# A change to a kernel

A Trainium2 kernel in Tile for eight cores. Each change is traced through the code before it is run; then its result is given, and at the end why.

## The inputs

From the reference program:

~~~python
kernel_name = 'mk_seq_postln_d1_jaxref_r4_e78b05'
~~~

The reference program's inputs, by name, type and shape, before any split over the cores:

~~~text
L0_attn_x: bfloat16 [2, 4096, 256]
L0_attn_w_q: bfloat16 [256, 256]
L0_attn_w_k: bfloat16 [256, 256]
L0_attn_w_v: bfloat16 [256, 256]
L0_attn_g_q: bfloat16 [16]
L0_attn_g_k: bfloat16 [16]
L0_attn_w_o: bfloat16 [256, 256]
L0_attn_b_o: bfloat16 [256]
L0_attn_gamma: bfloat16 [256]
L0_attn_beta: bfloat16 [256]
L0_ffn_w_gate: bfloat16 [704, 256]
L0_ffn_w_up: bfloat16 [704, 256]
L0_ffn_w_down: bfloat16 [256, 704]
~~~

## The kernel

This version passes the check below. Lines that stand in the diff are not repeated here, as marked.

~~~python
# ... lines 1 to 5 stand in the diff
I32 = mybir.dt.int32
# ... lines 7 to 24 stand in the diff
        mp = es.enter_context(tc.sbuf_pool(name="mod", bufs=6))
# ... lines 26 to 114 stand in the diff
        wdT = cp.tile([128, 6, 256], B, name="wdT")
        late = {}
        def rsqrt(dst, src, n, tag):
            t1 = wk.tile([128, n], F, name="rs1", tag="rs1" + tag)
            t2 = wk.tile([128, n], F, name="rs2", tag="rs2" + tag)
            V.tensor_scalar(t1[:].bitcast(I32), src.bitcast(I32), 1, None, ALU.logical_shift_right)
            V.tensor_scalar(t1[:].bitcast(I32), t1[:].bitcast(I32), -1.0, float(0x5F3759DF), ALU.mult, ALU.add)
            for it in range(3):
                V.tensor_tensor(t2[:], t1[:], t1[:], ALU.mult)
                V.scalar_tensor_tensor(t2[:], t2[:], -0.5, src, ALU.mult, ALU.mult)
                V.scalar_tensor_tensor(dst if it == 2 else t1[:], t2[:], 1.5, t1[:], ALU.add, ALU.mult)
        def ln_stats(src, n, tag):
            st = wk.tile([128, n, 6], F, name="st", tag="st" + tag)
            mv = wk.tile([128, n, 2], F, name="mv", tag="mv" + tag)
            for i in range(n):
# ... lines 130 to 146 stand in the diff
            V.tensor_reduce(am[:], g3(src), axis=AX.X, op=ALU.max, apply_absolute_value=True)
# ... lines 148 to 262 stand in the diff
                    r = 128 if i < 5 else 64
# ... lines 264 to 312 stand in the diff
                T.transpose(ph[0:r, i, :], hq[:, 128 * i : 128 * i + r], idb[:])
# ... lines 314 to 404 stand in the diff
~~~

## The check

Each version is built for the chip and then run in the instruction-level simulator with its race detector on. The run must end, and the outputs must be finite and agree with the reference within bounds. A version can fail by a data race, a semaphore race, a deadlock, NaN or inf, wrong values, a read of memory that it has not written, or a refusal by the build. The simulator fills memory that was never written with NaN and refuses most reads of bytes that still belong to an earlier tile. Tile gives a tile its slot at its first write; tiles of one tag take their slots in the order in which the code first writes them, while other ready work may be reordered; a deadlock over slots is found when the kernel is built.

## Change 1, to the kernel above

~~~diff
--- before.py
+++ after.py
@@ -1,5 +1,6 @@
 import concourse.bass as bass
 from concourse import mybir
+from contextlib import ExitStack
 F = mybir.dt.float32
 B = mybir.dt.bfloat16
 H = mybir.dt.float16
@@ -7,18 +8,83 @@
 ACTF = mybir.ActivationFunctionType
 ALU = mybir.AluOpType
 AX = mybir.AxisListType
+ET = mybir.EngineType
 SHARP = 15.0
 THR = 0.27
 NT = 32
-NG = 44
+MAGIC = 1.5 * 2.0**22
+CHUNKS = ((0, 512), (512, 384), (896, 128))
+SEGS = 4
+class Sched:
+    def __init__(self):
+        self.now = 0.0
+        self.free = dict(dve=0.0, pool=0.0, pe=0.0, act=0.0)
+        self.pm = [0.0, 0.0]
+        self.tasks = []
+        self.limit = dict(proj=2, quant=2)
+    def add(self, gen, kind=None):
+        self.tasks.append([gen, 0.0, 0, kind])
+        return self.tasks[-1]
+    def live(self):
+        seen = {}
+        for t in list(self.tasks):
+            seen[t[3]] = seen.get(t[3], 0) + 1
+            if seen[t[3]] <= self.limit.get(t[3], 1):
+                yield t
+    def _issue(self, t):
+        need = t[2]
+        start = max(self.now, t[1])
+        try:
+            chain, nxt = next(t[0])
+        except StopIteration:
+            self.tasks.remove(t)
+            return
+        if need:
+            start = max(start, self.pm[0])
+        for e, c in chain:
+            start = max(start, self.free[e]) + c
+            self.free[e] = start
+            start += 0.15
+        if need:
+            self.pm.pop(0)
+            self.pm.append(start)
+        t[1] = start
+        t[2] = nxt
+    def step(self, dt, act=True):
+        lim = 1.0
+        n = 0
+        progress = True
+        while progress and n < 4:
+            progress = False
+            for t in self.live():
+                if t[1] > self.now + 0.1:
+                    continue
+                if t[2] and self.pm[0] > self.now + 0.1:
+                    continue
+                if self.free["dve"] > self.now + lim or self.free["pe"] > self.now + 0.5:
+                    break
+                self._issue(t)
+                n += 1
+                progress = True
+                break
+        self.now += dt
+        self.free["pe"] = max(self.free["pe"], self.now)
+    def drain(self, until=None):
+        while self.tasks and (until is None or until in self.tasks):
+            best = None
+            for t in self.live():
+                r = max(t[1], self.pm[0] if t[2] else 0.0)
+                r = max(r, self.now)
+                if best is None or r < best[0] - 1e-9:
+                    best = (r, t)
+            self.now = max(self.now, best[0])
+            self._issue(best[1])
 def input_shard_spec():
     return {"L0_attn_x": ("core_a", None, None)}
 def kernel(tc, ins, outs):
     nc = tc.nc
-    x = ins["L0_attn_x"]
     out = outs[0]
     V, S, G, T = nc.vector, nc.scalar, nc.gpsimd, nc.tensor
-    from contextlib import ExitStack
     with ExitStack() as es:
         cp = es.enter_context(tc.sbuf_pool(name="const", bufs=1))
         wk = es.enter_context(tc.sbuf_pool(name="work", bufs=2))
@@ -26,89 +92,103 @@
         psS = es.enter_context(tc.psum_pool(name="psS", bufs=2))
         psA = es.enter_context(tc.psum_pool(name="psA", bufs=2))
         psM = es.enter_context(tc.psum_pool(name="psM", bufs=2))
-        pid = nc.sync.partition_id()
-        xo = cp.tile([128, 8, 256], B, name="xo")
-        xs = x[0, :, :]
-        for c in range(2):
-            nc.sync.dma_start(
-                out=xo[:, 4 * c : 4 * c + 4, :],
-                in_=xs[bass.ds((pid % 4) * 1024 + 512 * c, 512), :].rearrange("(t p) d -> p t d", p=128),
-            )
+        es.enter_context(tc.manual_schedule(engines={ET.PE, ET.Activation, ET.DVE, ET.Pool, ET.SP}))
+        xs = ins["L0_attn_x"][0, :, :]
         xb = cp.tile([128, NT, 256], B, name="xb", tag="big")
-        xsv = xs.rearrange("(t p) d -> p t d", p=128)
         wraw = cp.tile([128, 3, 2, 256], B, name="wraw")
-        for i, n in enumerate(("q", "k", "v")):
-            nc.scalar.dma_start(out=wraw[:, i], in_=ins["L0_attn_w_" + n][:, :].rearrange("(k p) n -> p k n", p=128))
-        for b in range(8):
-            nc.sync.dma_start(out=xb[:, 4 * b : 4 * b + 4, :], in_=xsv[:, 4 * b : 4 * b + 4, :])
         gam = cp.tile([128, 2], B, name="gam")
         bet = cp.tile([128, 2], B, name="bet")
-        nc.scalar.dma_start(out=gam[:], in_=ins["L0_attn_gamma"][:].rearrange("(k p) -> p k", p=128))
-        nc.scalar.dma_start(out=bet[:], in_=ins["L0_attn_beta"][:].rearrange("(k p) -> p k", p=128))
-        gqk = cp.tile([128, 2], B, name="gqk")
-        for h in range(8):
-            nc.gpsimd.dma_start(out=gqk[16 * h : 16 * h + 16, 0:1], in_=ins["L0_attn_g_q"][:].unsqueeze(1))
-            nc.gpsimd.dma_start(out=gqk[16 * h : 16 * h + 16, 1:2], in_=ins["L0_attn_g_k"][:].unsqueeze(1))
+        grow = cp.tile([128, 2, 16], B, name="grow")
+        bo = cp.tile([128, 256], B, name="bo")
         wo = cp.tile([128, 4, 256], B, name="wo")
-        V.memset(wo[:], 0.0)
-        wov = ins["L0_attn_w_o"][:, :].rearrange("(b j e d) n -> j d b e n", b=2, j=4, e=2, d=16)
-        for j in range(4):
-            for b in range(2):
-                nc.scalar.dma_start(out=wo[32 * j : 32 * j + 16, 2 * b : 2 * b + 2, :], in_=wov[j, :, b])
-        bo = cp.tile([128, 256], B, name="bo")
-        nc.scalar.dma_start(out=bo[:], in_=ins["L0_attn_b_o"][:].unsqueeze(0).to_broadcast((128, 256)))
         wgr = cp.tile([128, 2, 6, 256], B, name="wgr", tag="s8")
         wdr = cp.tile([128, 2, 704], B, name="wdr")
-        G.memset(wgr[64:128, :, 5, :], 0.0)
-        for i, n in enumerate(("gate", "up")):
-            w = ins["L0_ffn_w_" + n]
-            nc.gpsimd.dma_start(out=wgr[:, i, 0:5, :], in_=w[0:640, :].rearrange("(t p) d -> p t d", p=128))
-            nc.gpsimd.dma_start(out=wgr[0:64, i, 5, :], in_=w[640:704, :])
-        nc.gpsimd.dma_start(out=wdr[:], in_=ins["L0_ffn_w_down"][:, :].rearrange("(t p) d -> p t d", p=128))
+        xo = cp.tile([128, 8, 256], B, name="xo")
+        def load_xb(b, eng):
+            eng.dma_start(out=xb[:, 4 * b : 4 * b + 4, :], in_=xs[512 * b : 512 * b + 512, :].rearrange("(p t) d -> p t d", t=4))
+        def load_w(i, n, eng):
+            eng.dma_start(out=wraw[:, i], in_=ins["L0_attn_w_" + n][:, :].rearrange("(k p) n -> p k n", p=128))
+        load_xb(0, S)
+        load_w(1, "k", S)
+        S.dma_start(out=gam[:], in_=ins["L0_attn_gamma"][:].rearrange("(k p) -> p k", p=128))
+        S.dma_start(out=bet[:], in_=ins["L0_attn_beta"][:].rearrange("(k p) -> p k", p=128))
+        load_w(0, "q", S)
+        load_w(2, "v", S)
+        for i, n in enumerate(("q", "k")):
+            S.dma_start(out=grow[:, i, :], in_=ins["L0_attn_g_" + n][:].unsqueeze(0).to_broadcast((128, 16)))
+        pid = nc.sync.partition_id()
+        def load_xo(q0, nq, eng):
+            nt = nq // 128
+            eng.dma_start(
+                out=xo[:, q0 // 128 : q0 // 128 + nt, :],
+                in_=xs[bass.ds((pid % 4) * 1024 + q0, nq), :].rearrange("(p t) d -> p t d", t=nt),
+            )
+        load_xo(*CHUNKS[0], nc.sync)
+        for b in range(1, 8):
+            load_xb(b, nc.sync)
+        wov = ins["L0_attn_w_o"][:, :].rearrange("(b j e d) n -> j d b e n", b=2, j=4, e=2, d=16)
+        for c in CHUNKS[1:]:
+            load_xo(*c, nc.sync)
+        nc.sync.dma_start(out=bo[:], in_=ins["L0_attn_b_o"][:].unsqueeze(0).to_broadcast((128, 256)))
         idf = cp.tile([128, 128], F, name="idf")
         G.memset(idf[:], 0.0)
         G.affine_select(out=idf[:], in_=idf[:], compare_op=ALU.not_equal, fill=1.0, base=0, pattern=[[-1, 128]], channel_multiplier=1)
+        bm = cp.tile([128, 8], F, name="bm")
+        G.memset(bm[:], 1.0)
+        G.affine_select(out=bm[:], in_=bm[:], compare_op=ALU.is_ge, fill=0.0, base=0, pattern=[[-16, 8]], channel_multiplier=1)
+        G.affine_select(out=bm[:], in_=bm[:], compare_op=ALU.is_ge, fill=0.0, base=15, pattern=[[16, 8]], channel_multiplier=-1)
         idb = cp.tile([128, 128], B, name="idb")
         idh = cp.tile([128, 128], H, name="idh")
         V.tensor_copy(idb[:], idf[:])
         V.tensor_copy(idh[:], idf[:])
-        bm = cp.tile([128, 8], F, name="bm")
-        G.memset(bm[:], 1.0)
-        G.affine_select(out=bm[:], in_=bm[:], compare_op=ALU.is_ge, fill=0.0, base=0, pattern=[[-16, 8]], channel_multiplier=1)
-        G.affine_select(out=bm[:], in_=bm[:], compare_op=ALU.is_ge, fill=0.0, base=15, pattern=[[16, 8]], channel_multiplier=-1)
-        gqf = cp.tile([128, 2], F, name="gqf")
-        V.tensor_copy(gqf[:], gqk[:])
+        Vp = cp.tile([128, NT, 16, 32], B, name="Vp")
+        for t in range(8):
+            G.memset(Vp[:, 4 * t : 4 * t + 4, :, 16:32].bitcast(F) if False else Vp[:, 4 * t : 4 * t + 4, :, 16:32], 0.0)
+        G.memset(wo[:], 0.0)
+        G.memset(wgr[64:128, :, 5, :], 0.0)
+        for j in range(4):
+            for b in range(2):
+                nc.sync.dma_start(out=wo[32 * j : 32 * j + 16, 2 * b : 2 * b + 2, :], in_=wov[j, :, b])
+        for i, n in enumerate(("gate", "up")):
+            w = ins["L0_ffn_w_" + n]
+            nc.sync.dma_start(out=wgr[:, i, 0:5, :], in_=w[0:640, :].rearrange("(t p) d -> p t d", p=128))
+            nc.sync.dma_start(out=wgr[0:64, i, 5, :], in_=w[640:704, :])
+        nc.sync.dma_start(out=wdr[:], in_=ins["L0_ffn_w_down"][:, :].rearrange("(t p) d -> p t d", p=128))
+        mk = cp.tile([128, 2], F, name="mk")
+        gamf = cp.tile([128, 2], F, name="gamf")
+        wqk = cp.tile([128, 2, 2, 256], B, name="wqk")
+        betb = cp.tile([128, 2, 128], B, name="betb")
+        bias = cp.tile([128, 2, 256], F, name="bias")
         Gk = cp.tile([128, 8], H, name="Gk")
-        V.tensor_scalar(Gk[:], bm[:], gqf[:, 1:2], None, ALU.mult)
-        gqm = cp.tile([128, 8], F, name="gqm")
-        V.tensor_scalar(gqm[:], bm[:], gqf[:, 0:1], None, ALU.mult)
         Gq = cp.tile([128, 2, 4, 32], H, name="Gq")
-        mk = cp.tile([128, 2], F, name="mk")
-        for e in range(2):
-            src = gqm[:].rearrange("p (j e) -> p j e", e=2)[:, :, e : e + 1]
-            V.tensor_copy(Gq[:, e], src.to_broadcast((128, 4, 32)))
-            V.tensor_reduce(mk[:, e : e + 1], bm[:].rearrange("p (j e) -> p j e", e=2)[:, :, e], axis=AX.X, op=ALU.add)
-        ebias = cp.tile([128, 1], F, name="ebias")
-        V.memset(ebias[:], -2.0 * SHARP * THR)
-        gamf = cp.tile([128, 2], F, name="gamf")
-        V.tensor_copy(gamf[:], gam[:])
-        wqk = cp.tile([128, 2, 2, 256], B, name="wqk")
-        for i in range(2):
+        def consts1():
+            V.tensor_copy(gamf[:], gam[:])
+            for i in (1, 0):
+                for k in range(2):
+                    V.tensor_scalar(wqk[:, i, k, :], wraw[:, i, k, :], gamf[:, k : k + 1], None, ALU.mult)
             for k in range(2):
-                V.tensor_scalar(wqk[:, i, k, :], wraw[:, i, k, :], gamf[:, k : k + 1], None, ALU.mult)
-        betb = cp.tile([128, 2, 128], B, name="betb")
-        for k in range(2):
-            V.tensor_copy(betb[:, k, :], bet[:, k : k + 1].to_broadcast((128, 128)))
-        bias = cp.tile([128, 2, 256], F, name="bias")
-        pb = psM.tile([128, 512], F, name="pm", tag="pm")
-        for i in range(2):
-            for k in range(2):
-                T.matmul(pb[:, 256 * i : 256 * i + 256], lhsT=betb[:, k, :], rhs=wraw[:, i, k, :], start=(k == 0), stop=(k == 1))
-        V.tensor_copy(bias[:], pb[:].rearrange("p (i n) -> p i n", i=2))
+                V.tensor_copy(betb[:, k, :], bet[:, k : k + 1].to_broadcast((128, 128)))
+            pb = psM.tile([128, 512], F, name="pm", tag="pm")
+            for i in (1, 0):
+                for k in range(2):
+                    T.matmul(pb[:, 256 * i : 256 * i + 256], lhsT=betb[:, k, :], rhs=wraw[:, i, k, :], start=(k == 0), stop=(k == 1))
+            V.tensor_copy(bias[:], pb[:].rearrange("p (i n) -> p i n", i=2))
+            for e in range(2):
+                V.tensor_reduce(mk[:, e : e + 1], bm[:].rearrange("p (j e) -> p j e", e=2)[:, :, e], axis=AX.X, op=ALU.add)
+            m16 = wk.tile([128, 16], F, name="m16", tag="m16")
+            V.tensor_reduce(m16[:], idf[:].rearrange("p (h d) -> p d h", h=8), axis=AX.X, op=ALU.add)
+            gqf = cp.tile([128, 2], F, name="gqf")
+            for i in range(2):
+                g1 = wk.tile([128, 16], F, name="g1", tag="g1")
+                V.tensor_tensor(g1[:], grow[:, i, :], m16[:], ALU.mult)
+                V.tensor_reduce(gqf[:, i : i + 1], g1[:], axis=AX.X, op=ALU.add)
+            V.tensor_scalar(Gk[:], bm[:], gqf[:, 1:2], None, ALU.mult)
+            gqm = cp.tile([128, 8], F, name="gqm")
+            V.tensor_scalar(gqm[:], bm[:], gqf[:, 0:1], None, ALU.mult)
+            for e in range(2):
+                src = gqm[:].rearrange("p (j e) -> p j e", e=2)[:, :, e : e + 1]
+                V.tensor_copy(Gq[:, e], src.to_broadcast((128, 4, 32)))
         kT = cp.tile([128, 2, 4096], H, name="kT")
-        Vp = cp.tile([128, NT, 16, 32], B, name="Vp")
-        for t in range(4):
-            G.memset(Vp[:, 8 * t : 8 * t + 8, :, 16:32], 0.0)
         qm = cp.tile([128, 2, 2, 1024], H, name="qm")
         gq = cp.tile([128, 4, 1024], B, name="gq")
         wgT = cp.tile([128, 2, 2, 704], B, name="wgT")
@@ -130,17 +210,18 @@
                 V.bn_stats(st[:, i, :], src[i])
             for i in range(n):
                 V.bn_aggr(mv[:, i, :], st[:, i, :])
+            return mv
+        def ln_rstd(mv, n, tag):
             ve = wk.tile([128, n], F, name="ve", tag="ve" + tag)
             V.tensor_scalar(ve[:], mv[:, :, 1], 1e-5, None, ALU.add)
             rs = wk.tile([128, n], F, name="rstd", tag="rstd" + tag)
             rsqrt(rs[:], ve[:], n, "ln" + tag)
-            return mv, rs
-        MAGIC = 1.5 * 2.0**22
-        def quant(dst, src, ng, tag):
+            return rs
+        def quant(dst, src, ng):
             n = ng * 16
-            am = wk.tile([128, ng], F, name="am", tag="am" + tag)
-            sc = wk.tile([128, ng], F, name="scl", tag="scl" + tag)
-            inv = wk.tile([128, ng], F, name="inv", tag="inv" + tag)
+            am = wk.tile([128, ng], F, name="am", tag="am")
+            sc = wk.tile([128, ng], F, name="scl", tag="scl")
+            inv = wk.tile([128, ng], F, name="inv", tag="inv")
             a = wk.tile([128, n], F, name="qa", tag="qa")
             p = wk.tile([128, n], F, name="qp", tag="qp")
             g3 = lambda ap: ap.rearrange("p (g k) -> p g k", k=16)
@@ -148,115 +229,128 @@
             V.tensor_scalar(sc[:], am[:], (1.0 + 2.0**-22) / 6.0, 1e-12, ALU.mult, ALU.max)
             V.reciprocal(inv[:], sc[:])
             V.tensor_tensor(g3(a[:]), g3(src), inv[:].unsqueeze(2).to_broadcast((128, ng, 16)), ALU.mult)
+            u = n / 960.0
+            yield [("dve", 2 * u + 0.3 + ng * 0.0084)], 0
             V.tensor_scalar(p[:].bitcast(I32), a[:].bitcast(I32), 0x7F800000, None, ALU.bitwise_and)
             V.tensor_scalar(p[:], p[:], 1.0, MAGIC, ALU.max, ALU.mult)
             V.tensor_tensor(a[:], a[:], p[:], ALU.add)
+            yield [("dve", 2 * u + 0.3)], 0
             V.tensor_tensor(a[:], a[:], p[:], ALU.subtract)
             V.tensor_tensor(g3(dst), g3(a[:]), sc[:].unsqueeze(2).to_broadcast((128, ng, 16)), ALU.mult)
-        def proj_block(src, is_q, b4):
-            mv, rs = ln_stats([src[:, i, :] for i in range(4)], 4, "p")
+            yield [("dve", 2 * u + 0.2)], 0
+        def transpose_in(src, nt, tagp):
+            pz = psM.tile([128, 2, 512], B, name="pz", tag="pm")
+            for i in range(nt):
+                for k in range(2):
+                    T.transpose(pz[:, k, 128 * i : 128 * i + 128], src[:, i, 128 * k : 128 * k + 128], idb[:])
+            zT = wk.tile([128, 2, 512], B, name="zT", tag=tagp)
+            V.tensor_copy(zT[:, :, : 128 * nt], pz[:, :, : 128 * nt])
+            return zT
+        def proj(src, nt, is_q, tok0, fast=False):
+            n = 128 * nt
+            mv = ln_stats([src[:, i, :] for i in range(nt)], nt, "p")
+            yield [("dve", 0.42 * nt)], 0
+            rs = ln_rstd(mv, nt, "p")
             z = wk.tile([128, 4, 256], B, name="z", tag="z")
-            for i in range(4):
+            for i in range(nt):
                 V.tensor_scalar(z[:, i, :], src[:, i, :], mv[:, i, 0:1], rs[:, i : i + 1], ALU.subtract, ALU.mult)
-            yield
-            pz = psM.tile([128, 2, 512], B, name="pz", tag="pm")
-            for i in range(4):
-                for k in range(2):
-                    T.transpose(pz[:, k, 128 * i : 128 * i + 128], z[:, i, 128 * k : 128 * k + 128], idb[:])
-            zT = wk.tile([128, 2, 512], B, name="zT", tag="zT")
-            V.tensor_copy(zT[:], pz[:])
-            yield
+            yield [("dve", 1.2 + 0.27 * nt)], 1
+            zT = transpose_in(z, nt, "zT")
+            yield [("pe", 0.11 * nt), ("dve", 0.12 + 0.13 * nt)], 0 if is_q else 1
             if not is_q:
-                px = psM.tile([128, 2, 512], B, name="px", tag="pm")
-                for i in range(4):
+                xT = transpose_in(src, nt, "xT")
+                yield [("pe", 0.11 * nt), ("dve", 0.12 + 0.13 * nt)], 1
+            w = 0 if is_q else 1
+            for b in range(2):
+                cs = slice(128 * b, 128 * b + 128)
+                pk = psM.tile([128, 4, 128], F, name="pk", tag="pm")
+                for i in range(nt):
                     for k in range(2):
-                        T.transpose(px[:, k, 128 * i : 128 * i + 128], src[:, i, 128 * k : 128 * k + 128], idb[:])
-                xT = wk.tile([128, 2, 512], B, name="xT", tag="xT")
-                V.tensor_copy(xT[:], px[:])
-                yield
-            w = 0 if is_q else 1
-            kb = wk.tile([128, 4, 256], F, name="kb", tag="kb")
-            for hf in range(2):
-                pk = psM.tile([128, 2, 256], F, name="pk", tag="pm")
-                for i in range(2):
-                    for k in range(2):
-                        T.matmul(pk[:, i, :], lhsT=zT[:, k, 256 * hf + 128 * i : 256 * hf + 128 * i + 128], rhs=wqk[:, w, k, :], start=(k == 0), stop=(k == 1))
-                V.tensor_tensor(kb[:, 2 * hf : 2 * hf + 2, :], pk[:], bias[:, w : w + 1, :].to_broadcast((128, 2, 256)), ALU.add)
-                yield
-            sq = wk.tile([128, 4, 256], F, name="sq", tag="sq", bufs=1)
-            G.tensor_tensor(sq[:], kb[:], kb[:], ALU.mult)
-            yield
-            n2 = wk.tile([128, 64], F, name="n2", tag="n2")
-            V.tensor_reduce(n2[:], sq[:].rearrange("p t (h d) -> p (t h) d", d=16), axis=AX.X, op=ALU.add)
-            V.tensor_scalar(n2[:], n2[:], 1e-24, None, ALU.max)
-            rn = wk.tile([128, 64], F, name="rn", tag="rn")
-            rsqrt(rn[:], n2[:], 64, "n")
-            yield
-            kh = wk.tile([128, 4, 256], H, name="kh", tag="kh")
-            G.tensor_tensor(kh[:].rearrange("p t (h d) -> p (t h) d", d=16), kb[:].rearrange("p t (h d) -> p (t h) d", d=16), rn[:].unsqueeze(2).to_broadcast((128, 64, 16)), ALU.mult)
-            yield
-            pt = psM.tile([128, 2, 512], H, name="pt", tag="pm")
-            for i in range(4):
-                for k in range(2):
-                    T.transpose(pt[:, k, 128 * i : 128 * i + 128], kh[:, i, 128 * k : 128 * k + 128], idh[:])
-            tok = slice(512 * b4, 512 * b4 + 512)
-            if not is_q:
-                V.tensor_copy(kT[:, :, tok], pt[:])
-                yield
-                pg = psM.tile([128, 4, 16], F, name="pg", tag="pm")
-                for i in range(4):
-                    for b in range(2):
-                        T.matmul(pg[:, i, 8 * b : 8 * b + 8], lhsT=kT[:, b, 512 * b4 + 128 * i : 512 * b4 + 128 * i + 128], rhs=Gk[:], start=True, stop=True)
-                gk = wk.tile([128, 4, 16], F, name="gk", tag="gk")
-                S.activation(gk[:], pg[:], ACTF.Sigmoid)
-                V.tensor_scalar(gk[:], gk[:], 0.75, 0.25, ALU.mult, ALU.add)
-                yield
-                for hf in range(2):
-                    pv = psM.tile([128, 2, 256], F, name="pv", tag="pm")
-                    for i in range(2):
+                        T.matmul(pk[:, i, :], lhsT=zT[:, k, 128 * i : 128 * i + 128], rhs=wqk[:, w, k, cs], start=(k == 0), stop=(k == 1))
+                kb = wk.tile([128, 4, 128], F, name="kb", tag="kb")
+                V.tensor_tensor(kb[:, :nt], pk[:, :nt], bias[:, w : w + 1, cs].to_broadcast((128, nt, 128)), ALU.add)
+                yield [("pe", 0.11 * nt), ("dve", 0.12 + 0.14 * nt)], 0
+                sq = wk.tile([128, 4, 128], F, name="sq", tag="sq")
+                if fast:
+                    S.activation(sq[:, :nt], kb[:, :nt], ACTF.Square)
+                    yield [("act", 0.2 + 0.11 * nt)], 0
+                else:
+                    G.tensor_tensor(sq[:, :nt], kb[:, :nt], kb[:, :nt], ALU.mult)
+                    yield [("pool", 0.1 + 0.29 * nt)], 0
+                n2 = wk.tile([128, 32], F, name="n2", tag="n2")
+                rn = wk.tile([128, 32], F, name="rn", tag="rn")
+                nh = 8 * nt
+                hd = lambda ap: ap.rearrange("p t (h d) -> p (t h) d", d=16)
+                V.tensor_reduce(n2[:, :nh], hd(sq[:, :nt]), axis=AX.X, op=ALU.add)
+                V.tensor_scalar(n2[:, :nh], n2[:, :nh], 1e-24, None, ALU.max)
+                rsqrt(rn[:, :nh], n2[:, :nh], nh, "n")
+                yield [("dve", 0.06 + 0.14 * nt + 1.3)], 0
+                kh = wk.tile([128, 4, 128], H, name="kh", tag="kh")
+                eng = V if fast else G
+                eng.tensor_tensor(hd(kh[:, :nt]), hd(kb[:, :nt]), rn[:, :nh].unsqueeze(2).to_broadcast((128, nh, 16)), ALU.mult)
+                yield ([("dve", 0.1 + 0.14 * nt)] if fast else [("pool", 0.1 + 0.29 * nt)]), 1
+                pt = psM.tile([128, 512], H, name="pt", tag="pm")
+                for i in range(nt):
+                    T.transpose(pt[:, 128 * i : 128 * i + 128], kh[:, i, :], idh[:])
+                if is_q:
+                    for e in range(2):
+                        V.tensor_scalar(qm[:, b, e, tok0 : tok0 + n], pt[:, :n], mk[:, e : e + 1], None, ALU.mult)
+                    yield [("pe", 0.06 * nt), ("dve", 0.25 + 0.28 * nt)], 1 if b == 0 else 0
+                else:
+                    V.tensor_copy(kT[:, b, tok0 : tok0 + n], pt[:, :n])
+                    yield [("pe", 0.06 * nt), ("dve", 0.12 + 0.07 * nt)], 1
+                    pg = psM.tile([128, 4, 8], F, name="pg", tag="pm")
+                    for i in range(nt):
+                        T.matmul(pg[:, i, :], lhsT=kT[:, b, tok0 + 128 * i : tok0 + 128 * i + 128], rhs=Gk[:], start=True, stop=True)
+                    gk = wk.tile([128, 4, 8], F, name="gk", tag="gk")
+                    S.activation(gk[:, :nt], pg[:, :nt], ACTF.Sigmoid)
+                    V.tensor_scalar(gk[:, :nt], gk[:, :nt], 0.75, 0.25, ALU.mult, ALU.add)
+                    yield [("pe", 0.03 * nt), ("act", 0.2), ("dve", 0.1)], 1
+                    pv = psM.tile([128, 4, 128], F, name="pv", tag="pm")
+                    for i in range(nt):
                         for k in range(2):
-                            T.matmul(pv[:, i, :], lhsT=xT[:, k, 256 * hf + 128 * i : 256 * hf + 128 * i + 128], rhs=wraw[:, 2, k, :], start=(k == 0), stop=(k == 1))
-                    t0 = 4 * b4 + 2 * hf
-                    for i in range(2):
-                        V.tensor_tensor(
-                            Vp[:, t0 + i, :, 0:16],
-                            pv[:, i, :].rearrange("p (h d) -> p h d", d=16),
-                            gk[:, 2 * hf + i, :].unsqueeze(2).to_broadcast((128, 16, 16)),
-                            ALU.mult,
-                        )
-                    yield
-            else:
-                qh = wk.tile([128, 2, 512], H, name="qh", tag="qh")
-                V.tensor_copy(qh[:], pt[:])
+                            T.matmul(pv[:, i, :], lhsT=xT[:, k, 128 * i : 128 * i + 128], rhs=wraw[:, 2, k, cs], start=(k == 0), stop=(k == 1))
+                    t0 = tok0 // 128
+                    V.tensor_tensor(
+                        Vp[:, t0 : t0 + nt, 8 * b : 8 * b + 8, 0:16],
+                        pv[:, :nt].rearrange("p t (h d) -> p t h d", d=16),
+                        gk[:, :nt].unsqueeze(3).to_broadcast((128, nt, 8, 16)),
+                        ALU.mult,
+                    )
+                    done.add((tok0 // 512, b))
+                    yield [("pe", 0.11 * nt), ("dve", 0.12 + 0.14 * nt)], 1 if b == 0 else 0
+        done = set()
+        def gateq(q0, nq):
+            yield [], 1
+            for b in range(2):
                 for e in range(2):
-                    V.tensor_scalar(qm[:, :, e, tok], qh[:], mk[:, e : e + 1], None, ALU.mult)
-                yield
-                for b in range(2):
-                    for e in range(2):
-                        pg = psM.tile([128, 512], F, name="pgq", tag="pm")
-                        T.matmul(pg[:], lhsT=Gq[:, e].rearrange("p j d -> p (j d)"), rhs=qh[:, b, :], start=True, stop=True)
-                        sg = wk.tile([128, 512], F, name="sg", tag="sg")
-                        S.activation(sg[:], pg[:], ACTF.Sigmoid)
-                        V.tensor_scalar(gq[:, 2 * b + e, tok], sg[:], 0.75, 0.25, ALU.mult, ALU.add)
-                        yield
+                    pg = psM.tile([128, 512], F, name="pgq", tag="pm")
+                    T.matmul(pg[:, :nq], lhsT=Gq[:, e].rearrange("p j d -> p (j d)"), rhs=qm[:, b, e, q0 : q0 + nq], start=True, stop=True)
+                    sg = wk.tile([128, 512], F, name="sg", tag="sg")
+                    S.activation(sg[:, :nq], pg[:, :nq], ACTF.Sigmoid)
+                    V.tensor_scalar(gq[:, 2 * b + e, q0 : q0 + nq], sg[:, :nq], 0.75, 0.25, ALU.mult, ALU.add)
+                    yield [("pe", 0.25), ("act", 0.5), ("dve", 0.4)], 1
+            done.add(("gq", q0))
+        def seq(*gens):
+            for g in gens:
+                yield from g
         def weight_prep():
             wgq = cp.tile([128, 2, 6, 256], B, name="wgq", tag="s6")
             for i in range(2):
                 for t in range(0, 6, 2):
-                    quant(wgq[:, i, t : t + 2, :].rearrange("p t d -> p (t d)"), wgr[:, i, t : t + 2, :].rearrange("p t d -> p (t d)"), 32, "w")
-                    yield
+                    yield from quant(wgq[:, i, t : t + 2, :].rearrange("p t d -> p (t d)"), wgr[:, i, t : t + 2, :].rearrange("p t d -> p (t d)"), 32)
+                yield [], 1
                 for k in range(2):
                     pw = psM.tile([128, 768], B, name="pw", tag="pm")
                     for t in range(6):
                         T.transpose(pw[:, 128 * t : 128 * t + 128], wgq[:, i, t, 128 * k : 128 * k + 128], idb[:])
                     V.tensor_copy(wgT[:, i, k, :], pw[:, 0:704])
-                    yield
+                    yield [("pe", 0.33), ("dve", 0.6)], 1
             wdq = cp.tile([128, 2, 704], B, name="wdq")
             for t in range(2):
-                quant(wdq[:, t, 0:352], wdr[:, t, 0:352], 22, "w2")
-                yield
-                quant(wdq[:, t, 352:704], wdr[:, t, 352:704], 22, "w2")
-                yield
+                yield from quant(wdq[:, t, 0:352], wdr[:, t, 0:352], 22)
+                yield from quant(wdq[:, t, 352:704], wdr[:, t, 352:704], 22)
+            yield [], 1
             for t in range(2):
                 pw = psM.tile([128, 6, 128], B, name="pw2", tag="pm")
                 for i in range(6):
@@ -264,49 +358,49 @@
                     T.transpose(pw[0:r, i, :], wdq[:, t, 128 * i : 128 * i + r], idb[:])
                 V.tensor_copy(wdT[:, 0:5, 128 * t : 128 * t + 128], pw[:, 0:5, :])
                 V.tensor_copy(wdT[0:64, 5, 128 * t : 128 * t + 128], pw[0:64, 5, :])
-                yield
-            xr = late["xr"] = cp.tile([128, 8, 256], F, name="xr", tag="s8")
-            for i in range(8):
-                G.tensor_tensor(xr[:, i, :], xo[:, i, :], bo[:], ALU.add)
+                yield [("pe", 0.33), ("dve", 0.8)], 1
         def ffn_tile(fz, q0, ti, yo, yi):
+            yield [], 1
             po = psM.tile([128, 256], F, name="po", tag="pm")
             for g in range(4):
                 T.matmul(po[:], lhsT=fz[:, g, 128 * ti : 128 * ti + 128], rhs=wo[:, g, :], start=(g == 0), stop=(g == 3))
             y = wk.tile([128, 256], F, name="y", tag="y")
             V.tensor_tensor(y[:], po[:], late["xr"][:, q0 // 128 + ti, :], ALU.add)
-            yield
-            mv, rs = ln_stats([y[:]], 1, "a")
+            mv = ln_stats([y[:]], 1, "a")
+            yield [("pe", 0.45), ("dve", 0.9)], 0
+            rs = ln_rstd(mv, 1, "a")
             x1 = wk.tile([128, 256], F, name="x1", tag="x1")
             V.tensor_scalar(x1[:], y[:], mv[:, 0, 0:1], rs[:, 0:1], ALU.subtract, ALU.mult)
-            yield
+            yield [("dve", 1.4)], 0
             xq = wk.tile([128, 256], B, name="xq", tag="xq")
-            quant(xq[:], x1[:], 16, "x")
-            yield
+            yield from quant(xq[:], x1[:], 16)
+            yield [], 1
             px = psM.tile([128, 2, 128], B, name="pxq", tag="pm")
             for k in range(2):
                 T.transpose(px[:, k, :], xq[:, 128 * k : 128 * k + 128], idb[:])
             xqT = wk.tile([128, 2, 128], B, name="xqT", tag="xqT")
             V.tensor_copy(xqT[:], px[:])
-            yield
-            h = wk.tile([128, 704], F, name="h", tag="h", bufs=1)
+            yield [("pe", 0.15), ("dve", 0.3)], 1
+            h = wk.tile([128, 704], F, name="h", tag="h", bufs=2)
             for hf in range(2):
                 fs = slice(352 * hf, 352 * hf + 352)
                 pgt = psM.tile([128, 352], F, name="pgt", tag="pm")
-                put = psM.tile([128, 352], F, name="put", tag="pm")
                 for k in range(2):
                     T.matmul(pgt[:], lhsT=xqT[:, k, :], rhs=wgT[:, 0, k, fs], start=(k == 0), stop=(k == 1))
-                for k in range(2):
-                    T.matmul(put[:], lhsT=xqT[:, k, :], rhs=wgT[:, 1, k, fs], start=(k == 0), stop=(k == 1))
                 sg = wk.tile([128, 352], F, name="sgf", tag="sg")
                 S.activation(sg[:], pgt[:], ACTF.Sigmoid)
                 V.tensor_tensor(sg[:], pgt[:], sg[:], ALU.mult)
+                yield [("pe", 0.35), ("act", 0.4), ("dve", 0.5)], 1
+                put = psM.tile([128, 352], F, name="put", tag="pm")
+                for k in range(2):
+                    T.matmul(put[:], lhsT=xqT[:, k, :], rhs=wgT[:, 1, k, fs], start=(k == 0), stop=(k == 1))
                 V.tensor_tensor(h[:, fs], put[:], sg[:], ALU.mult)
-                yield
+                yield [("pe", 0.35), ("dve", 0.5)], 1 if hf == 0 else 0
             hq = wk.tile([128, 704], B, name="hq", tag="hq")
             for hf in range(2):
                 fs = slice(352 * hf, 352 * hf + 352)
-                quant(hq[:, fs], h[:, fs], 22, "w2")
-                yield
+                yield from quant(hq[:, fs], h[:, fs], 22)
+            yield [], 1
             ph = psM.tile([128, 6, 128], B, name="ph", tag="pm")
             for i in range(6):
                 r = 128 if i < 5 else 64
@@ -314,91 +408,113 @@
             hT = wk.tile([128, 6, 128], B, name="hT", tag="hT")
             V.tensor_copy(hT[:, 0:5, :], ph[:, 0:5, :])
             V.tensor_copy(hT[0:64, 5, :], ph[0:64, 5, :])
-            yield
+            yield [("pe", 0.35), ("dve", 0.8)], 1
             pd = psM.tile([128, 256], F, name="pd", tag="pm")
             for i in range(6):
                 r = 128 if i < 5 else 64
                 T.matmul(pd[:], lhsT=hT[0:r, i, :], rhs=wdT[0:r, i, :], start=(i == 0), stop=(i == 5))
             y2 = wk.tile([128, 256], F, name="y2", tag="y2")
             V.tensor_tensor(y2[:], pd[:], x1[:], ALU.add)
-            yield
-            mv, rs = ln_stats([y2[:]], 1, "b")
+            mv = ln_stats([y2[:]], 1, "b")
+            yield [("pe", 0.65), ("dve", 0.9)], 0
+            rs = ln_rstd(mv, 1, "b")
             V.tensor_scalar(yo[:, yi, :], y2[:], mv[:, 0, 0:1], rs[:, 0:1], ALU.subtract, ALU.mult)
-            yield
+            yield [("dve", 1.4)], 0
         ov = out[:, :, :].rearrange("b (s n) d -> (b s) n d", s=4)
-        def send(yo, every, q0, n, cc, recv):
-            cc.remote_dma_broadcast_einops(every[:], yo[:], remote_sem=recv, repeat="R p f -> S p R f")
-            cc.wait_inc(recv, 16, acquire=[every[:]])
         def post(fz, q0, nq):
             nt = nq // 128
-            yo = cp.tile([128, nt, 256], B, name=f"yo{q0}", tag="yo")
+            if q0 == 0:
+                xr = late["xr"] = cp.tile([128, 8, 256], F, name="xr", tag="fa")
+                for i in range(8):
+                    G.tensor_tensor(xr[:, i, :], xo[:, i, :], bo[:], ALU.add)
+                    yield [("pool", 0.65)], 0
+            yo = cp.tile([128, nt, 256], B, name=f"yo{q0}")
+            gens = [ffn_tile(fz, q0, ti, yo, ti) for ti in range(nt)]
+            yield from seq(*gens)
             every = cp.tile([128, 8, nt * 256], B, name=f"ev{q0}", tag="big")
-            for ti in range(nt):
-                yield from ffn_tile(fz, q0, ti, yo, ti)
             with tc.collective(replica_groups=[list(range(8))], shared_outs=[every[:]], sems=1) as cc:
                 (recv,) = cc.sems
                 cc.remote_dma_broadcast_einops(every[:], yo[:].rearrange("p t d -> p (t d)"), remote_sem=recv, repeat="R p f -> S p R f")
                 cc.wait_inc(recv, 16, acquire=[every[:]])
             for r in range(8):
-                eng = nc.sync if r % 2 == 0 else nc.gpsimd
-                eng.dma_start(
-                    out=ov[r, q0 : q0 + nq, :].rearrange("(t p) d -> p t d", p=128),
+                nc.sync.dma_start(
+                    out=ov[r, q0 : q0 + nq, :].rearrange("(p t) d -> p t d", t=nt),
                     in_=every[:, r, :].rearrange("p (t d) -> p t d", d=256),
                 )
-            yield
-        def run(g):
-            for _ in g:
-                pass
-        side = []
-        def advance(n):
-            while n > 0 and side:
-                try:
-                    next(side[0])
-                    n -= 1
-                except StopIteration:
-                    side.pop(0)
-        run(proj_block(xo[:, 0:4, :], True, 0))
-        run(proj_block(xb[:, 0:4, :], False, 0))
-        blocks = {b: proj_block(xb[:, 4 * b : 4 * b + 4, :], False, b) for b in range(1, 8)}
-        side += [blocks[b] for b in range(1, 8)]
-        side.append(proj_block(xo[:, 4:8, :], True, 1))
-        side.append(weight_prep())
-        chunks = [(0, 512), (512, 512)]
+            yield [], 0
+        sc = Sched()
+        consts1()
+        blocks = {}
+        kv0 = sc.add(proj(xb[:, 0:4, :], 4, False, 0, fast=True), "proj")
+        q0t = sc.add(proj(xo[:, 0:4, :], 4, True, 0, fast=True), "proj")
+        sc.drain(kv0)
+        sc.drain(q0t)
+        sc.add(gateq(*CHUNKS[0]), "gate")
+        for b in range(1, 8):
+            blocks[b] = sc.add(proj(xb[:, 4 * b : 4 * b + 4, :], 4, False, 512 * b), "proj")
+        for q0, nq in CHUNKS[1:]:
+            sc.add(seq(proj(xo[:, q0 // 128 : (q0 + nq) // 128, :], nq // 128, True, q0), gateq(q0, nq)), "proj")
+        sc.add(weight_prep(), "quant")
         pend = []
-        fzs = {}
         def flush(keep):
             while len(pend) > keep:
                 pend.pop(0)()
-        for q0, nq in chunks:
-            fz = cp.tile([128, 4, nq], B, name=f"fz{q0}", tag="fz" if q0 == 0 else "s6")
-            for b in range(2):
-                for e in range(2):
-                    g = 2 * b + e
-                    acc = psA.tile([128, nq], F, name="acc", tag="acc")
-                    for t in range(NT):
-                        if q0 == 0 and g == 0:
-                            while t // 4 in blocks and blocks[t // 4] in side and side[0] is not blocks[t // 4]:
-                                advance(1)
-                            if t % 4 == 0 and t > 0:
-                                bl = blocks[t // 4]
-                                while bl in side:
-                                    advance(1)
-                        for jp in range(2):
-                            ps = psS.tile([128, 2, 512], F, name="ps", tag="ps")
+        def stream(q0, nq, g, tiles, acc):
+            b, e = g // 2, g % 2
+            per = 512 // nq if nq <= 256 else 1
+            w = per * nq
+            tl = list(tiles)
+            for s0 in range(0, len(tl), per):
+                ts = tl[s0 : s0 + per]
+                for t in ts:
+                    blk = t // 4
+                    while blk in blocks and (blk, b) not in done:
+                        assert blocks[blk] in sc.tasks
+                        sc.drain_one = None
+                        sc._force(blocks[blk])
+                for jp in range(2):
+                    ps = psS.tile([128, 2, 512], F, name="ps", tag="ps")
+                    for u, t in enumerate(ts):
+                        for jj in range(2):
+                            j = 2 * jp + jj
+                            T.matmul(ps[:, jj, nq * u : nq * u + nq], lhsT=kT[32 * j : 32 * j + 32, b, 128 * t : 128 * t + 128], rhs=qm[32 * j : 32 * j + 32, b, e, q0 : q0 + nq], start=True, stop=True)
+                    m = mp.tile([128, 2, 512], B, name="m", tag="m")
+                    S.activation(m[:, :, :w], ps[:, :, :w], ACTF.Sigmoid, bias=-2.0 * SHARP * THR, scale=2.0 * SHARP)
+                    def av(m=m, jp=jp, ts=ts, first=(s0 == 0), last=(s0 + per >= len(tl))):
+                        for u, t in enumerate(ts):
                             for jj in range(2):
                                 j = 2 * jp + jj
-                                T.matmul(ps[:, jj, :nq], lhsT=kT[32 * j : 32 * j + 32, b, 128 * t : 128 * t + 128], rhs=qm[32 * j : 32 * j + 32, b, e, q0 : q0 + nq], start=True, stop=True)
-                            m = mp.tile([128, 2, 512], B, name="m", tag="m")
-                            S.activation(m[:], ps[:], ACTF.Sigmoid, bias=ebias[:], scale=2.0 * SHARP)
-                            def av(m=m, jp=jp, t=t, b=b, e=e, acc=acc, nq=nq):
-                                for jj in range(2):
-                                    j = 2 * jp + jj
-                                    T.matmul(acc[32 * j : 32 * j + 32, :], lhsT=Vp[:, t, 8 * b + 2 * j + e, :], rhs=m[:, jj, :nq], start=(t == 0), stop=(t == NT - 1))
-                            pend.append(av)
-                            flush(2)
-                        advance(2 if (q0 == 0 and g == 0) else 1)
-                    flush(0)
-                    V.tensor_tensor(fz[:, g, :], acc[:], gq[:, g, q0 : q0 + nq], ALU.mult)
-            side.append(post(fz, q0, nq))
-        while side:
-            advance(1)
+                                T.matmul(acc[32 * j : 32 * j + 32, :nq], lhsT=Vp[:, t, 8 * b + 2 * j + e, :], rhs=m[:, jj, nq * u : nq * u + nq], start=(first and u == 0), stop=(last and u == per - 1))
+                    pend.append(av)
+                    if jp == 1:
+                        flush(2)
+                    sc.step(0.052 + 2 * w / 1200.0)
+            flush(0)
+        def _force(t):
+            sc.now = max(sc.now, t[1], sc.pm[0] if t[2] else 0.0)
+            sc._issue(t)
+        sc._force = _force
+        for ci, (q0, nq) in enumerate(CHUNKS):
+            fz = cp.tile([128, 4, nq], B, name=f"fz{q0}", tag=("fz0", "s6", "fz2")[ci])
+            if ci == 0:
+                fa = cp.tile([128, 4, 512], F, name="fa", tag="fa")
+                per = NT // SEGS
+                for sg in range(SEGS):
+                    for g in range(4):
+                        acc = psA.tile([128, 512], F, name="acc", tag="acc")
+                        stream(q0, nq, g, range(per * sg, per * sg + per), acc)
+                        if sg == 0:
+                            V.tensor_copy(fa[:, g, :], acc[:])
+                        else:
+                            V.tensor_tensor(fa[:, g, :], acc[:], fa[:, g, :], ALU.add)
+                        sc.free["dve"] = max(sc.free["dve"], sc.now) + 0.65
+                        if sg == SEGS - 1:
+                            G.tensor_tensor(fz[:, g, :], fa[:, g, :], gq[:, g, q0 : q0 + nq], ALU.mult)
+            else:
+                for g in range(4):
+                    acc = psA.tile([128, 512], F, name="acc", tag="acc")
+                    stream(q0, nq, g, range(NT), acc)
+                    V.tensor_tensor(fz[:, g, :], acc[:, :nq], gq[:, g, q0 : q0 + nq], ALU.mult)
+                    sc.free["dve"] = max(sc.free["dve"], sc.now) + 0.65
+            sc.add(post(fz, q0, nq), "quant")
+        sc.drain()
~~~

### Trace

1. Hunks in order.
 - Header: `NG` goes, and `CHUNKS`, `SEGS` and a Python `Sched` that picks generator order at build time arrive.
 - Loads: all tracing sits under `tc.manual_schedule(...)`; loads move to `S` and `nc.sync`; `xb` and `xo` become partition-major; `gqk` becomes `grow`; `ebias` is dropped; constants move into `consts1`.
 - `ln_stats` splits off `ln_rstd`; `quant` becomes a generator with shared tags `am`, `scl`, `inv`; `proj` works per head half `b`; `gateq` reads `qm`, not `qh`.
 - `ffn_tile`: `h` gets two buffers, and `put` comes after a yield. `post`: `xr` moves to tag `fa`, each `yo` gets its own slot, all output DMAs go on `nc.sync`.
 - Main loop: three chunks, chunk 0 in four segments summed into `fa`, and forced key blocks.

2. Token order. `load_xb` puts row 512b+4p+t at `xb[p, 4b+t]`. Keys are only summed over, and `kT` and `Vp` for a block come from the same `src`, so both use column 128i+p for row 4p+i. For queries, `load_xo` places row q0+nt·p+t; `xr` is indexed `q0 // 128 + ti`, and the output uses `"(p t) d -> p t d", t=nt`. For (512, 384) nt is 3 on both ends; for (896, 128) it is 1. The orders agree.

3. Gains. `m16` sums `idf[p, 16h+d]` over h, giving 1 where p mod 16 = d. `grow*m16` reduced over d gives g[p mod 16], which is what the eight `gqk` DMAs per gain gave. `bm` and `idf` are written by `G` ahead of `consts1`. Does `gateq` lose heads by reading masked `qm`? `mk[:, e]` keeps heads of parity e, and `Gq[:, e]` is nonzero only on those rows, so the product is unchanged.

4. PSUM. `psS` takes 2 slots of 4096 B (4 banks), `psA` 2 banks, `psM` 2 banks: 8. `pz` is 2·512·2 = 2048 B; `pk` and `pv` are 4·128·4 = 2048 B; `pw` is 1536 B. All fit one bank.

5. Accumulation. Chunk 0 and 1 have `per` = 1; chunk 2 has per = 4, w = 512, s0 = 0, 4, …, 28. In `ps[:, jj, 128u:…]` each of four matmuls has `start=True` in the bank for jj. The Trainium skill (PSUM) says a start clears bits, not data; these groups are single matmuls on disjoint columns, so nothing is lost. Row tile j stays in its own bank jj for one `ps`, so the warning about different row tiles in one bank does not apply. For `acc`, each j owns one 32-partition quadrant; `start=(first and u == 0)` fires once per quadrant and `stop` at s0+4 ≥ 32, u = 3. In `pk` and `pv`, group i finishes both k before i+1 starts. `acc` columns beyond nq are never read (`acc[:, :nq]`).

6. Chunk 0 segments. Segment 0 copies `acc` to `fa[:, g]`; segments 1 to 3 add. At sg = 3 `G` multiplies `fa` by `gq` in SBUF, legal for that engine. Thirty-two tiles in 8s: the sum is complete.

7. Are `kT`, `Vp` written before reading? `stream` loops `while blk in blocks and (blk, b) not in done` and forces the block; `done.add` follows the `Vp` write. Block 0 is drained first. `Vp[..., 16:32]` is zeroed by `G` at the start. `proj` for `xo[:, 0:4]` is drained too, so `qm` of chunk 0 is there.

8. Chunks 1 and 2 have no such guard on `qm`, `gq` or `wgT`. Could the stream read them unwritten? Chunk 0 makes 4·4·8·2 = 256 steps of 0.052+1024/1200 = 0.905, about 232 modelled µs. Modelled DVE work: a block is 5.24+2·3.78 = 12.8, seven give 90; the two later query tasks and all gates about 22; `weight_prep` about 43; `acc` evacuations 10. That is about 166 of 232. `live()` favours tasks in list order, blocks before the query tasks before `weight_prep`, and `step` keeps issuing until DVE is one unit ahead. Everything is issued in chunk 0 with room, so `post` meets finished `wgT` and `wdT`, and `s6` passes from `wgq` to `fz512` after its last read.

9. Slots with interleaved generators. At most two `proj` tasks hold tiles: when segment 1 forces block 3, block 1 is past its last access, and at most two blocks hold `zT`, `xT`, `kb`. Tags have 2 slots. Every `pm` tile is filled and evacuated between two yields, as is the gate's `sg`. The FFN `sg` lives over one yield, but two `quant` tasks hold at most two, when the gates are done. `x1`, `h`, `hq` likewise are one per task. `m`: at most four pending against 6 slots. Slots come from a free pool, so uneven progress of two posts does not block.

10. Tag `big`: `every` for q0 = 0 follows all block reads of `xb`, since segment 3, g = 2, 3 force block 7, b = 1. Tag `fa`: `xr` is first written in `post(0)`, after the last `G` read of `fa`; both are 8192 B. Later posts come behind it in the list and read `late["xr"]` when set. Whether the collective holds peers off the slot rests on its ready signals; that code is as before in form.

11. Space, in bytes per partition, with 32-byte padding. Const: xb 16384, Vp 32768, kT 16384, qm 8192, gq 8192, fa 8192, wgr 6144, wgq 6144, wgT 5632, xo 4096, fz0 4096, yo 4096 (three), wraw 3072, wdT 3072, wdr 2816, wdq 2816, wo 2048, wqk 2048, bias 2048, fz2 1024, bo 512, betb 512, idf 512, Gq 512, idb+idh 512, small 320: 142144. mod: 6·2048 = 12288. work: large tags 27648 and small tags 1408, doubled 58112. Total 212544 against about 208 KiB (the skill's SBUF page). It fits with a few hundred bytes spare; narrow, since any hidden constant counts.

12. Operands. `bias=-2.0 * SHARP * THR` is now a number; the ScalarE page allows immediates for bias. The `Vp` product has three free dims (t, h, d), which the three 3-D patterns allow. `kh` is fp16 and transposes through `idh` into an fp16 `pt`. Reads of `pt` by `V` are PSUM reads, legal at any dtype. `_force` is bound before the first `stream` call; `done` is set before the first `next`. The `.bitcast(F) if False` expression takes its second branch.

13. Weighing. No fault was followed to the end. The riskiest new access is the unguarded read of `qm` and `wgT` after chunk 0, closed by the `live()` order and the step count; the block reads are closed by `while blk in blocks and (blk, b) not in done`. The residual risks are the thin space margin and the builder's handling of the numeric bias. The forecast is a pass.

Verdict before the run: it passes the check (chance of passing: 75 in 100).

### Result

The version passed the check.

## Why change 1 passed

A near version deadlocked:

~~~text
concourse.bass_interp.DeadlockException: Deadlock detected!
Tile zT_1151 (needed by I-1152, InstTensorCopy from kernel.py::240) is waiting for a slot of tag 'zT' (without tag= or offset=, a tile's tag is its name) of pool 'work' (bufs=2); all of that tag's slots are held by zT_915, zT_998.
If the tiles on a line above must be live at the same time, raise bufs= for their tag or give some of them another tag.
Core 0, ins I-1162, InstBNStats from kernel.py::203 deadlocked waiting for instruction I-1152, InstTensorCopy from kernel.py::240 to start in instruction I-1162
[cut]
~~~

From that version to this one (the hunks that bear on the fault; 4 others are left out):

~~~diff
--- before.py
+++ after.py
@@ -22,7 +22,14 @@
         self.pm = [0.0, 0.0]
         self.tasks = []
-    def add(self, gen, name=None):
-        self.tasks.append([gen, 0.0, 0, name])
+        self.limit = dict(proj=2, quant=2)
+    def add(self, gen, kind=None):
+        self.tasks.append([gen, 0.0, 0, kind])
         return self.tasks[-1]
+    def live(self):
+        seen = {}
+        for t in list(self.tasks):
+            seen[t[3]] = seen.get(t[3], 0) + 1
+            if seen[t[3]] <= self.limit.get(t[3], 1):
+                yield t
     def _issue(self, t):
         need = t[2]
@@ -50,5 +57,5 @@
         while progress and n < 4:
             progress = False
-            for t in list(self.tasks):
+            for t in self.live():
                 if t[1] > self.now + 0.1:
                     continue
@@ -66,5 +73,5 @@
         while self.tasks and (until is None or until in self.tasks):
             best = None
-            for k, t in enumerate(self.tasks):
+            for t in self.live():
                 r = max(t[1], self.pm[0] if t[2] else 0.0)
                 r = max(r, self.now)
@@ -438,14 +446,14 @@
         consts1()
         blocks = {}
-        kv0 = sc.add(proj(xb[:, 0:4, :], 4, False, 0, fast=True))
-        q0t = sc.add(proj(xo[:, 0:4, :], 4, True, 0, fast=True))
+        kv0 = sc.add(proj(xb[:, 0:4, :], 4, False, 0, fast=True), "proj")
+        q0t = sc.add(proj(xo[:, 0:4, :], 4, True, 0, fast=True), "proj")
         sc.drain(kv0)
         sc.drain(q0t)
-        sc.add(gateq(*CHUNKS[0]))
+        sc.add(gateq(*CHUNKS[0]), "gate")
         for b in range(1, 8):
-            blocks[b] = sc.add(proj(xb[:, 4 * b : 4 * b + 4, :], 4, False, 512 * b))
+            blocks[b] = sc.add(proj(xb[:, 4 * b : 4 * b + 4, :], 4, False, 512 * b), "proj")
         for q0, nq in CHUNKS[1:]:
-            sc.add(seq(proj(xo[:, q0 // 128 : (q0 + nq) // 128, :], nq // 128, True, q0), gateq(q0, nq)))
-        sc.add(weight_prep())
+            sc.add(seq(proj(xo[:, q0 // 128 : (q0 + nq) // 128, :], nq // 128, True, q0), gateq(q0, nq)), "proj")
+        sc.add(weight_prep(), "quant")
         pend = []
         def flush(keep):
~~~

The likeliest break was the number of projections open at once. In `proj`, `zT` is written by `transpose_in`, then stays live across yields until the `b = 1` matmuls that make `pk`. Tag `zT` has two slots (`bufs=2`).

The near version's scheduler walked `list(self.tasks)` in `step` and all of `self.tasks` in `drain`, so a third projection could start while two were unfinished. Its message shows this: `zT_1151`, needed by I-1152, waits while `zT_915` and `zT_998` hold both slots. I-1162 waits for I-1152 to start. The holders' remaining reads likely stand behind I-1152 in the order that `manual_schedule` keeps; the message does not print them.

Here `self.limit = dict(proj=2, quant=2)` and `live()` offer only the first two tasks of each of these kinds, and every projection after the drained pair is added as `"proj"`. `_force` bypasses `live()`, yet stays within two: segment 0, g = 2 does not go on until block 1 is through `(1, 1)`, past its last `zT` and `xT` reads, so if segment 1 has to force block 3, at most two blocks hold slots. Later segments repeat this pairwise.

The deciding rule, from the message and the code: where `manual_schedule` keeps the order, while `bufs` tiles of one tag are live, a further one must not be first written ahead of the accesses that free a slot, when those accesses stand behind that write.

On a chip. No chip run of this version is shown, and a pass in the simulator leaves that open.

The trace in hindsight. The forecast was right. Step 9 decided it: two `proj` tasks at most, including under `_force`. It did not quote `self.limit` or `live()`, which hold outside forcing. Recounted and found true: 256 steps at 0.905 give about 232; a block 12.8; `weight_prep` about 42; four pending `m` tiles; the space sum 142144 + 12288 + 58112 = 212544, leaving a few hundred bytes of about 208 KiB. Step 10 leaves the collective's slot safety to ready signals and to code "as before in form", which is not a proof. The pass settles the doubts over space and the numeric bias for the build, and over reads of `qm` and `wgT` after chunk 0 for this order.

To carry over. When generators that hold tiles across yields are interleaved under a fixed order, count how many can be open at once, by the scheduler and by any forced path, against the `bufs` of each tag they hold.
